# A change to a kernel

A Trainium2 kernel in raw Bass. Each change is traced through the code before it is run; then its result is given, and at the end why.

## The inputs

The reference program's inputs, by name, type and shape:

~~~text
x: float32 [2, 1024, 256]
cond_256: float32 [2, 64]
mask_SxS_bk1: bool [1024, 1024]
L0_cond_rms_w: float32 [256]
L0_cond_wg_W: float32 [256, 8]
L0_cond_wg_b: float32 [8]
L0_cond_gg_W: float32 [64, 8]
L0_cond_gg_b: float32 [8]
L0_cond_W1: float32 [8, 256, 512]
L0_cond_b1: float32 [8, 512]
L0_cond_W2: float32 [8, 512, 512]
L0_cond_b2: float32 [8, 512]
L0_cond_W3: float32 [8, 512, 256]
L0_cond_b3: float32 [8, 256]
L0_attn_Wqkv: float32 [256, 768]
L0_attn_bqkv: float32 [768]
L0_attn_Wg: float32 [256, 682]
L0_attn_bg: float32 [682]
L0_attn_Wu: float32 [256, 682]
L0_attn_bu: float32 [682]
L0_attn_Wd: float32 [682, 256]
L0_attn_bd: float32 [256]
L0_attn_g1: float32 [256]
L0_attn_b1: float32 [256]
L0_attn_g2: float32 [256]
L0_attn_b2: float32 [256]
L0_cond2_Wq: float32 [256, 256]
L0_cond2_Wk: float32 [256, 256]
L0_cond2_Wv: float32 [256, 256]
L0_cond2_Wo: float32 [256, 256]
L0_cond2_rms_scale: float32 [256]
L0_cond2_Wc: float32 [512, 64]
L0_cond2_bc: float32 [512]
L0_ffn_gate_w: float32 [16, 256]
L0_ffn_w_gate: float32 [16, 256, 128]
L0_ffn_w_up: float32 [16, 256, 128]
L0_ffn_w_down: float32 [16, 128, 256]
L0_ffn_sw_gate: float32 [256, 128]
L0_ffn_sw_up: float32 [256, 128]
L0_ffn_sw_down: float32 [128, 256]
~~~

## The kernel

This version passes the check below. Parts that the changes do not touch are left out, as marked.

~~~python
from contextlib import ExitStack
import concourse.bass as bass
from concourse import mybir
ALU = mybir.AluOpType
ACT = mybir.ActivationFunctionType
F32 = mybir.dt.float32
F32R = mybir.dt.float32r
BF16 = mybir.dt.bfloat16
I32 = mybir.dt.int32
U32 = mybir.dt.uint32
U8 = mybir.dt.uint8
AX = mybir.AxisListType
P = 128
GT = 512
ET = 256
PASSES = ((0, 0), (0, 1), (1, 0))
# ... lines 17 to 19 left out
        self.eng, self.sem, self.base, self.k = eng, sem, 0, 0
    def on(self, eng):
        self.eng = eng
        return self
    def link(self, ins):
        self.k += 1
        ins.then_inc(self.sem, 1)
        self.eng.wait_ge(self.sem, self.base + self.k)
def adaln_block(nc, d, out):
    T, D = d["x"].shape
    B = d["cond"].shape[0]
    S = T // B
    C = d["cond"].shape[1]
    NT, KC, G = T // P, D // P, T // GT
    TG = GT // P
    NB = NT // B
    E1, _, M1 = d["W1"].shape
    MC = M1 // P
# ... lines 38 to 40 left out
    E2, _, H2 = d["w_gate"].shape
    HD = 16
    NH = D // HD
    HC = NH // KC
    VW = HD + 2
    LW = D + 2
    QT = S // P
    with ExitStack() as ctx:
        def sem(name):
            return ctx.enter_context(nc.semaphore(name))
        def sb(name, shape, dt=F32):
            return ctx.enter_context(nc.sbuf_tensor(name, shape, dt))
        psum = ctx.enter_context(nc.psum_tensor("psum", [P, 8, GT], F32))
        ps = [psum[:, i, :] for i in range(8)]
        ident = sb("ident", [P, P])
        act_hi = sb("act_hi", [P, KC, T], F32R)
        act_lo = sb("act_lo", [P, KC, T], F32R)
        actT = (act_hi, act_lo)
        y = sb("y", [P, NT, D])
        TILES = 2 * T // ET + 2 * (E1 - 2) + 2
        LONG = (TILES + T // ET) * ET
        x_rows = nc.dram_tensor("x_rows", [LONG, D], F32, kind="Internal").ap()
        y_rows = nc.dram_tensor("y_rows", [LONG, D], F32, kind="Internal").ap()
        top2 = sb("top2", [P, NT, 8])
        place = sb("place", [P, NT, 2], U32)
        tiles = sb("tiles", [P, 3, E1], I32)
        dve_chain = Chain(None, sem("dve_chain"))
        turned, hi_done, lo_done = sem("tr_turned"), sem("tr_hi"), sem("tr_lo")
        turns_done = [0]
# ... lines 70 to 75 left out
                def _(pe):
                    for u in range(KC * G):
                        k, g = u % KC, u // KC
                        if u >= 4:
                            pe.wait_ge(lo_done, n0 + u - 3)
                        for j in range(TG):
                            t = pe.transpose(ps[u % 4][:, j * P:(j + 1) * P],
                                             src[:, g * TG + j, k * P:(k + 1) * P], ident[:, :])
                        t.then_inc(turned, 1)
                @block.scalar
                def _(act):
                    for u in range(KC * G):
                        k, g = u % KC, u // KC
                        act.wait_ge(turned, n0 + u + 1)
                        act.activation(act_hi[:, k, g * GT:(g + 1) * GT], ps[u % 4][:, :],
                                       ACT.Copy).then_inc(hi_done, 1)
                @block.vector
                def _(dve):
                    for u in range(KC * G):
                        k, g = u % KC, u // KC
                        sl = slice(g * GT, (g + 1) * GT)
                        dve.wait_ge(hi_done, n0 + u + 1)
                        dve.tensor_tensor(act_lo[:, k, sl], ps[u % 4][:, :], act_hi[:, k, sl],
                                          ALU.subtract).then_inc(lo_done, 1)
        def norm_rows(chain, act_req, act_ack, n_done, var_ap, tmp, eps, scale=1.0):
# ... lines 101 to 113 left out
                def sbl(name, shape, dt=F32):
                    return st.enter_context(nc.sbuf_tensor(name, shape, dt))
# ... lines 116 to 291 left out
        def stage_experts1():
            win, wsp = [sem(f"e1_win{n}") for n in range(3)], sem("e1_wsplit")
# ... lines 294 to 305 left out
            with ExitStack() as st:
                def sbl(name, shape, dt=F32):
                    return st.enter_context(nc.sbuf_tensor(name, shape, dt))
# ... lines 309 to 315 left out
                rawb, bias = sbl("e1_rawb", [P, 2, MC]), sbl("e1_bias", [P, 2, 2, MC])
                rawb3, bias3 = sbl("e1_rawb3", [P, D]), sbl("e1_bias3", [P, 2, D])
                block = st.enter_context(nc.Block())
                def experts(eng, between, step):
                    def turn(t, last):
                        for par in range(2):
                            e = bass.ds(2 * t + par, 1)
                            count = eng.value_load(tiles[0:1, 0, e], min_val=2, max_val=T // ET)
                            first = eng.value_load(tiles[0:1, 1, e], min_val=0, max_val=TILES - 3)
# ... lines 325 to 332 left out
                    first = eng.value_load(tiles[0:1, 1, E1 - 1:E1], min_val=0, max_val=TILES - 3)
# ... lines 334 to 339 left out
                def _(sp):
                    def load_weights(e):
                        for n, (name, (o, o_end, c)) in enumerate(zip(("W1", "W2", "W3"), PARTS)):
                            src = d[name].rearrange("e (c p) n -> p e c n", p=P)[:, bass.ds(e, 1), :, :]
# ... lines 344 to 369 left out
                def _(pe):
# ... lines 371 to 377 left out
                    def hidden(wt, o, kc, src, n, half):
                        for m in range(MC):
# ... lines 380 to 382 left out
                            bank = ps[c // 2][:, (c % 2) * ET:(c % 2 + 1) * ET]
# ... lines 384 to 412 left out
                def _(act):
# ... lines 414 to 418 left out
                    def step(n, par, par3, at):
# ... lines 420 to 422 left out
                        for c in range(CH):
# ... lines 424 to 428 left out
                            act.activation(u[:, c // 2, c % 2, :], ps[c // 2][:, (c % 2) * ET:(c % 2 + 1) * ET],
                                           ACT.Relu, bias=bias[:, par, c // MC, c % MC:c % MC + 1]).then_inc(evac, 1)
# ... lines 431 to 434 left out
                def _(pool):
# ... lines 436 to 442 left out
                    first = pool.value_load(tiles[0:1, 1, E1 - 1:E1], min_val=0, max_val=TILES - 3)
                    with pool.Fori(first + count + 1, LONG // ET) as n:
                        pool.dma_start(rows(y_rows, n), tile4(nobody)).then_inc(unused, 16)
                    def step(n, par, par3, _):
                        for c in range(CP):
# ... lines 448 to 450 left out
                            pool.tensor_tensor(h[1][:, k:k + 2, :], u[:, c, :, :], h[0][:, k:k + 2, :],
                                               ALU.subtract).then_inc(h_s, 1)
# ... lines 453 to 457 left out
                def _(dve):
# ... lines 459 to 461 left out
                    def split_weights(par, e, n):
# ... lines 463 to 469 left out
                        dve.tensor_tensor(w[par][1][:, o:o_end], raw[:, o:o_end], w[par][0][:, o:o_end],
                                          ALU.subtract).then_inc(wsp, 1)
                    def rows_lo(n):
                        dve.wait_ge(xhi, n + 1)
                        dve.tensor_tensor(xs[1][:, :, :], ps[5][:, :].rearrange("p (k t) -> p k t", k=KC),
                                          xs[0][:, :, :], ALU.subtract).then_inc(xsp, 1)
                    def hi(n, c):
                        h = (h1, h2)[c // (CP // 2)]
                        k = 2 * (c % (CP // 2))
                        dve.wait_ge(evac, (n + 1) * CH + 2 * c + 2)
                        dve.tensor_copy(h[0][:, k:k + 2, :], u[:, c, :, :]).then_inc(h_hi, 1)
                    def output(n, par3):
                        dve.wait_ge(o_ps, n + 1)
                        dve.wait_ge(stored, (n + 1) * 16)
                        dve.tensor_tensor(yo[:, :, :], ps[4][:, :].rearrange("p (j d) -> p j d", j=TT),
                                          bias3[:, par3, :].unsqueeze(1).to_broadcast([P, TT, D]),
                                          ALU.add).then_inc(o_add, 1)
                    def step(n, par, par3, at):
                        def next_weights(part):
                            if at is not None and not (at[2] and at[1]):
                                if part == 0:
                                    ch.base, ch.k = before + (2 * at[0] + at[1]) * 5, 0
                                split_weights(1 - par, 2 * at[0] + at[1] + 1, part)
                        for c in range(CP // 2):
                            hi(n, c)
                        next_weights(0)
                        output(n, par3)
                        rows_lo(n + 1)
                        next_weights(1)
                        for c in range(CP // 2, CP):
                            hi(n, c)
                        next_weights(2)
                    for n in range(3):
                        split_weights(0, 0, n)
                    before = ch.k
                    rows_lo(0)
# ... lines 506 to 607 stand in the diff
                        pool.memset(kt_s[p_][0][:, 2 * D:2 * D + 2].bitcast(F32), 0.0).then_inc(ones, 1)
                        pool.memset(kt_s[p_][1][:, 2 * D:2 * D + 2].bitcast(F32), 0.0).then_inc(ones, 1)
# ... lines 610 to 654 stand in the diff
                last = dve.bn_stats(stats[:, i, :], src[:, i, :])
            ch.link(last)
            for i in range(NT):
                last = dve.bn_aggr(mv[:, i, :], stats[:, i, :])
            ch.link(last)
            norm_rows(ch, req, ack, n_done, mv[:, :, 1], rstd[:, :], eps)
            for i in range(NT):
                last = dve.tensor_scalar(src[:, i, :], src[:, i, :], mv[:, i, 0:1], rstd[:, i:i + 1],
                                         ALU.subtract, ALU.mult)
            ch.link(last)
# ... lines 665 to 709 stand in the diff
            h32d, ops, used = sem("ff_h32"), sem("ff_ops"), sem("ff_used")
            req, ack, gin = sem("ff_req"), sem("ff_ack"), sem("ff_gin")
            padded = sem("ff_padded")
            with ExitStack() as st:
                def sbl(name, shape, dt=F32):
                    return st.enter_context(nc.sbuf_tensor(name, shape, dt))
                raw = sbl("ff_raw", [P, KC, F])
                wg = [sbl(f"ff_wg{h}", [P, KC, FC * P], F32R) for h in "hl"]
                wu = [sbl(f"ff_wu{h}", [P, KC, FC * P], F32R) for h in "hl"]
                wd = [sbl(f"ff_wd{h}", [P, FC, D], F32R) for h in "hl"]
                bg, bu = sbl("ff_bg", [P, FC]), sbl("ff_bu", [P, FC])
                sl_sb, h32 = sbl("ff_silusb", [P, 2, GT]), sbl("ff_h32sb", [P, 2, GT])
                hh = [sbl(f"ff_h{h}", [P, FC, GT], F32R) for h in "hl"]
                gb = sbl("ff_gb", [P, 3, D])
                stats, mv, rstd = sbl("ff_stats", [P, NT, 6]), sbl("ff_mv", [P, NT, 2]), sbl("ff_rstd", [P, NT])
                block = st.enter_context(nc.Block())
                @block.sync
                def _(sp):
                    sp.wait_ge(padded, 2)
                    sp.dma_start(raw[:, :, :], d["Wg"].rearrange("(k p) n -> p k n", p=P)).then_inc(w_in, 16)
                    for v, s_ in ((bg, "bg"), (bu, "bu")):
                        sp.dma_start(v[:, 0:FC - 1], d[s_ + "_cols"]).then_inc(gin, 16)
                        sp.dma_start(v[0:FR, FC - 1:FC], d[s_][(FC - 1) * P:F].rearrange("(p a) -> p a", a=1), allow_slow_non_contiguous=True).then_inc(gin, 16)
                    for n, name in enumerate(("g2", "be2", "bd")):
                        sp.dma_start(gb[:, n, :], d[name].partition_broadcast(P)).then_inc(gin, 16)
                    sp.wait_ge(wsp, 1)
                    sp.dma_start(raw[:, :, :], d["Wu"].rearrange("(k p) n -> p k n", p=P)).then_inc(w_in, 16)
                    sp.wait_ge(wsp, 2)
                    rawd = raw[:, :, :].rearrange("p k n -> p (k n)")
                    sp.dma_start(rawd[:, 0:(FC - 1) * D].rearrange("p (c n) -> p c n", n=D),
                                 d["Wd"][0:(FC - 1) * P].rearrange("(c p) n -> p c n", p=P)).then_inc(w_in, 16)
                    sp.wait_ge(wsp, 3)
                    sp.dma_start(rawd[0:FR, 0:D], d["Wd"][(FC - 1) * P:F]).then_inc(w_in, 16)
                @block.tensor
                def _(pe):
                    def up(s):
                        g, m = s // FC, s % FC
                        for v, (wt, bank) in enumerate(((wg, ps[s % 2]), (wu, ps[2 + s % 2]))):
                            if s == 0:
                                pe.wait_ge(wsp, v + 1)
# ... lines 750 to 756 left out
                    def down(g):
                        if g == 0:
                            pe.wait_ge(wsp, 4)
# ... lines 760 to 776 left out
                def _(act):
                    act.wait_ge(gin, 16 * 7)
                    for s in range(G * FC):
# ... lines 780 to 783 left out
                        act.activation(sl_sb[:, s % 2, :], ps[s % 2][:, :], ACT.Silu,
                                       bias=bg[:, m:m + 1]).then_inc(sil, 1)
# ... lines 786 to 788 left out
                def _(pool):
                    pool.memset(bg[:, FC - 1:FC], 0.0).then_inc(padded, 1)
                    pool.memset(bu[:, FC - 1:FC], 0.0).then_inc(padded, 1)
                    for s in range(G * FC):
                        m = s % FC
                        pool.wait_ge(hhi, s + 1)
                        pool.tensor_tensor(hh[1][:, m, :], h32[:, s % 2, :], hh[0][:, m, :],
                                           ALU.subtract).then_inc(hsp, 1)
# ... lines 797 to 840 left out
        def stage_residual():
            xin, radd = [sem(f"re_x{g}") for g in range(G)], sem("re_add")
            with ExitStack() as st:
# ... lines 844 to 846 left out
                def _(sp):
                    for g in range(G):
                        sp.dma_start(xk[:, g * TG:(g + 1) * TG, :], x_tok[:, g * TG:(g + 1) * TG, :]).then_inc(xin[g], 16)
                @block.vector
                def _(dve):
                    for g in range(G):
                        sl = slice(g * TG, (g + 1) * TG)
                        dve.wait_ge(xin[g], 16)
                        dve.tensor_tensor(y[:, sl, :], y[:, sl, :], xk[:, sl, :], ALU.add).then_inc(radd, 1)
        def stage_project(kT, v_tok, n_live, live_at, mbias, pen, onesb, identb):
            w_in, wsp = sem("pj_win"), sem("pj_wsplit")
            qps, qhi, qlo, vps, vev = (sem(f"pj_{x}") for x in ("qps", "qhi", "qlo", "vps", "vev"))
            m_in, cnt_in, cnt_ps, mready, cset = (sem(f"pj_{x}") for x in ("min", "cntin", "cntps", "mready", "cset"))
            with ExitStack() as st:
                def sbl(name, shape, dt=F32):
                    return st.enter_context(nc.sbuf_tensor(name, shape, dt))
# ... lines 863 to 867 left out
                cnt, rc, keys = sbl("pj_cnt", [P, QT]), sbl("pj_rc", [P, QT]), sbl("pj_keys", [P, QT])
# ... lines 869 to 873 left out
                def _(sp):
                    for n, name in enumerate(("WqT", "WkT", "WvT")):
                        sp.dma_start(raw[:, n, :, :], d[name].rearrange("(k p) n -> p k n", p=P)).then_inc(w_in, 16)
                    sp.dma_start(m32[:, :, :], d["mask"].rearrange("(q p) t -> p q t", p=P)).then_inc(m_in, 16)
                @block.gpsimd
                def _(pool):
                    pool.memset(one[:, :], 1.0).then_inc(cset, 1)
                    pool.iota(rank[:, :], pattern=[[1, QT]], base=0, channel_multiplier=0,
                              allow_small_or_imprecise_dtypes=True).then_inc(cset, 1)
# ... lines 883 to 909 left out
                def _(act):
                    for u in range(2 * KC * G):
                        m, g = u // G % KC, u % G
                        dst = (qp, kT)[u // (KC * G)][0]
                        act.wait_ge(qps, u + 1)
                        act.activation(dst[:, m, g * GT:(g + 1) * GT], ps[u % 4][:, :], ACT.Copy).then_inc(qhi, 1)
                    for i in range(NT):
                        act.wait_ge(vps, i + 1)
                        act.activation(v_tok[:, i, :], ps[4 + i % 3][:, 0:D], ACT.Copy).then_inc(vev, 1)
                @block.vector
                def _(dve):
# ... lines 921 to 924 left out
                    for u in range(2 * KC * G):
                        m, g = u // G % KC, u % G
                        hi, lo = (qp, kT)[u // (KC * G)]
# ... lines 928 to 955 left out
        def stage_attention(kT, v_tok, n_live, live_at, mbias, pen, identb):
# ... lines 957 to 960 left out
            with ExitStack() as st:
                def sbl(name, shape, dt=F32):
                    return st.enter_context(nc.sbuf_tensor(name, shape, dt))
# ... lines 964 to 1109 left out
                def _(dve):
# ... lines 1111 to 1114 left out
                    LAG = 4
# ... lines 1116 to 1165 left out
                def sbl(name, shape, dt=F32):
                    return st.enter_context(nc.sbuf_tensor(name, shape, dt))
# ... lines 1168 to 1177 left out
                def _(sp):
                    sp.dma_start(raw[:, :, :], d["WoT"].rearrange("(k p) n -> p k n", p=P)).then_inc(w_in, 16)
                    sp.dma_start(wc[:, :], d["WcT"]).then_inc(cin, 16)
                    sp.dma_start(cT[:, :], d["condT"]).then_inc(cin, 16)
                    sp.dma_start(bc[:, :], d["bc"].partition_broadcast(P)).then_inc(cin, 16)
                    sp.dma_start(rs[:, :], d["rms_scale"].partition_broadcast(P)).then_inc(cin, 16)
# ... lines 1184 to 1232 left out
        def stage_gate2(xc, comb):
            names = ("gin", "sq", "gate_rows", "gps", "gsp", "lps", "ein", "eout", "isq", "iroot")
            gin, sq, r1, gps, gsp, lps, ein, eout, isq, iroot = (sem(f"g2_{x}") for x in names)
            with ExitStack() as st:
                def sbl(name, shape, dt=F32):
                    return st.enter_context(nc.sbuf_tensor(name, shape, dt))
# ... lines 1239 to 1246 left out
                def _(sp):
                    sp.dma_start(gw[:, :], d["gate_w"]).then_inc(gin, 16)
# ... lines 1249 to 1306 left out
        def stage_experts2(comb):
            names = ("wsp", "dve", "hps", "sil", "h32", "hhi", "hsp", "ops", "used", "out")
            win = [sem(f"e2_win{n}") for n in range(2)]
            wsp, dch, hps, sil, h32d, hhi, hsp, ops, used, stored = (sem(f"e2_{x}") for x in names)
            LAG = 2
# ... lines 1312 to 1316 left out
            with ExitStack() as st:
                def sbl(name, shape, dt=F32):
                    return st.enter_context(nc.sbuf_tensor(name, shape, dt))
# ... lines 1320 to 1325 left out
                def _(sp):
                    def load(e, slot):
                        for name, o, c, n in (("w_gate", 0, KC, H2), ("w_up", OU, KC, H2), ("w_down", OD, 1, D)):
                            src = d[name].rearrange("e (c p) n -> p e c n", p=P)[:, bass.ds(e, 1), :, :]
# ... lines 1330 to 1399 left out
                def _(pool):
                    def body(s, step, *_):
                        if s is None:
                            return
                        pool.wait_ge(hhi, step + 1)
                        pool.tensor_tensor(hh[1][:, s % HS, :], h32[:, s % 2, :], hh[0][:, s % HS, :],
                                           ALU.subtract).then_inc(hsp, 1)
                    hidden_steps(pool, body)
                @block.vector
                def _(dve):
                    dve.nop().then_inc(h32d, 2)
                    dve.nop().then_inc(used, 4)
                    def split(par, loads, ch):
                        dve.wait_ge(win[par], 48 * loads)
                        ch.link(dve.tensor_copy(w[par][0][:, :], raw[:, par, :]))
                        dve.tensor_tensor(w[par][1][:, :], raw[:, par, :], w[par][0][:, :], ALU.subtract).then_inc(wsp, 1)
# ... lines 1416 to 1418 left out
                    def body(s, step, out_s, t, last_turn):
                        if s is not None:
# ... lines 1421 to 1424 left out
                            dve.tensor_tensor(h32[:, s % 2, :], ps[2 + s % 2][:, :], sl_sb[:, s % 2, :],
                                              ALU.mult).then_inc(h32d, 1)
                            dve.wait_ge(h32d, step + 3)
                            dve.tensor_copy(hh[0][:, s % HS, :], h32[:, s % 2, :]).then_inc(hhi, 1)
                        if out_s is not None:
                            g = out_s % G
                            first = (step - LAG) * TG
                            for j in range(TG):
                                i = g * TG + j
                                dve.wait_ge(ops, first + j + 1)
                                dve.wait_ge(used, first + 1)
                                dve.scalar_tensor_tensor(out=y[:, i, :], in0=ps[4 + j][:, 0:D],
                                                         scalar=comb[:, i, bass.ds(2 * t + out_s // G, 1)],
                                                         in1=y[:, i, :], op0=ALU.mult, op1=ALU.add).then_inc(used, 1)
                            if g == G - 1 and s is not None:
                                par = out_s // G
                                if not (last_turn and par):
                                    chains[par].base, chains[par].k = t + 1, 0
                                    split(par, t + 2, chains[par])
# ... lines 1444 to 1455 stand in the diff
        v_tok = sb("v_tok", [P, NT, D])
        with ExitStack() as st:
            def sbm(name, shape, dt=F32):
                return st.enter_context(nc.sbuf_tensor(name, shape, dt))
            kT = [sbm(f"kT{h}", [P, KC, T], F32R) for h in "hl"]
            mbias = sbm("mbias", [P, QT, S], BF16)
            n_live, live_at = sbm("n_live", [P, 1], I32), sbm("live_at", [P, 8], I32)
            pen, identb = sbm("pen", [P, QT]), sbm("identb", [P, P], BF16)
            stage_project(kT, v_tok, n_live, live_at, mbias, pen, None, identb)
            stage_attention(kT, v_tok, n_live, live_at, mbias, pen, identb)
        transpose_stage(v_tok)
        comb = sb("comb", [P, NT, E2 + 1])
# ... lines 1468 to 1509 left out
~~~

## The check

Each version is built for the chip and then run in the instruction-level simulator with its race detector on. The run must end, and the outputs must be finite and agree with the reference within bounds. A version can fail by a data race, a semaphore race, a deadlock, NaN or inf, wrong values, a read of memory that it has not written, or a refusal by the build. The simulator fills memory that was never written with NaN and refuses most reads of bytes that still belong to an earlier tile. The race detector takes semaphore waits and drains, with what follows from them, as order. Queue order serves between TensorE's matmuls and transposes, except in the row-tile case below; on another engine it does not order a compute instruction's write after an earlier compute instruction's read, whatever the distance. It also counts as data races, when nothing orders them, two engines on one PSUM bank and 32-partition quadrant, reads included; two matmuls from different row tiles of one tiling mode into one bank and quadrant; and two Pool instructions in which different Q7 cores both read or both write the same 16 partitions, the cores being counted from each operand's start partition. A wait on an engine's compute instruction covers its earlier compute instructions. Most reads of SBUF or PSUM bytes last written under another tensor's name are refused, padding included.

## Change 1, to the kernel above

~~~diff
--- before.py
+++ after.py
@@ -506,102 +506,196 @@
                     dve.wait_ge(zeroed, 5)
                     n = experts(dve, lambda *_: None, step)
                     output(n, 1)
-        def stage_combine():
-            gathered, added = [sem(f"co_in{g}") for g in range(G)], sem("co_add")
-            with ExitStack() as st:
-                two = st.enter_context(nc.sbuf_tensor("co_two", [P, NT, 2, D], F32))
-                block = st.enter_context(nc.Block())
-                @block.gpsimd
-                def _(pool):
-                    for i in range(NT):
-                        for n in range(2):
-                            pool.indirect_dma_start(
-                                out=two[:, i, n, :], out_offset=None, in_=y_rows,
-                                in_offset=bass.IndirectOffsetOnAxis(ap=place[:, i, n:n + 1], axis=0))\
-                                .then_inc(gathered[i // TG], 16)
-                @block.vector
-                def _(dve):
-                    for g in range(G):
-                        dve.wait_ge(gathered[g], 16 * 2 * TG)
-                        for i in range(g * TG, (g + 1) * TG):
-                            dve.tensor_scalar(y[:, i, :], two[:, i, 0, :], top2[:, i, 0:1], None,
-                                              ALU.mult).then_inc(added, 1)
-                        dve.wait_ge(added, (g + 1) * TG)
-                        for i in range(g * TG, (g + 1) * TG):
-                            dve.scalar_tensor_tensor(out=y[:, i, :], in0=two[:, i, 1, :], scalar=top2[:, i, 1:2],
-                                                     in1=y[:, i, :], op0=ALU.mult, op1=ALU.add)
         def weights_split(dve, ch, pairs, done):
             for raw, hi, lo in pairs:
                 ch.link(dve.tensor_copy(hi, raw))
                 dve.tensor_tensor(lo, raw, hi, ALU.subtract).then_inc(done, 1)
-        def stage_linear_attention():
-            kvh = [ctx.enter_context(nc.sbuf_tensor(f"la_kv{h}", [P, B, KC, LW], F32R)) for h in "hl"]
-            w_in, wsp = sem("la_win"), sem("la_wsplit")
-            qps, qu, qm, qe = sem("la_qps"), sem("la_qu"), sem("la_qm"), sem("la_qe")
-            kps, kt, ke, ks = sem("la_kps"), sem("la_kt"), sem("la_ke"), sem("la_ks")
-            kvps, kvs, ones = sem("la_kvps"), sem("la_kvs"), sem("la_ones")
+        def norm_root(chain, req, var_ap, tmp, eps, scale=1.0):
+            chain.eng.tensor_scalar(tmp, var_ap, scale, eps, ALU.mult, ALU.add).then_inc(req, 1)
+        def stage_linear_attention(qp):
+            gathered = [sem(f"la_in{g}") for g in range(G)]
+            w_in, wsp, ones, gin = sem("la_win"), sem("la_wsplit"), sem("la_ones"), sem("la_gin")
+            half, summed = sem("la_half"), sem("la_summed")
+            qps, qact, qsum, qhi = sem("la_qps"), sem("la_qact"), sem("la_qsum"), sem("la_qhi")
+            kps, kt, ke, ksum, khi = sem("la_kps"), sem("la_kt"), sem("la_ke"), sem("la_ksum"), sem("la_khi")
+            qlo, klo = [sem(f"la_qlo{n}") for n in range(2)], [sem(f"la_klo{n}") for n in range(2)]
+            kvps, kvdone, nps, nuse = sem("la_kvps"), sem("la_kvdone"), sem("la_nps"), sem("la_nuse")
+            rreq, root, normed = sem("la_rreq"), sem("la_root"), sem("la_normed")
+            n0 = turns_done[0]
+            turns_done[0] += 2 * KC * G
             with ExitStack() as st:
                 def sbl(name, shape, dt=F32):
                     return st.enter_context(nc.sbuf_tensor(name, shape, dt))
+                two = sbl("la_two", [P, NT, 2, D])
                 raw = sbl("la_raw", [P, KC, 3 * D])
                 w = [sbl(f"la_w{h}", [P, KC, 3 * D], F32R) for h in "hl"]
                 bq, bkv = sbl("la_bq", [P, KC]), sbl("la_bkv", [P, 2 * D])
-                qu_sb, qe_sb = sbl("la_qusb", [P, 2, GT]), sbl("la_qesb", [P, 2, GT])
-                kv32, kme = sbl("la_kv32", [P, 2, 2 * D]), sbl("la_kme", [P, 2, D])
+                qe_sb, qr_sb = sbl("la_qesb", [P, 2, GT]), sbl("la_qrsb", [P, 2, GT])
+                KS = 3
+                kv32, ke_sb = sbl("la_kv32", [P, KS, 2 * D]), sbl("la_kesb", [P, KS, D])
                 kt_s = [[sbl(f"la_kt{p}{h}", [P, 2 * D + 2], F32R) for h in "hl"] for p in range(2)]
+                kvh = [sbl(f"la_kv{h}", [P, B, KC, LW], F32R) for h in "hl"]
+                den = sbl("la_den", [P, NT])
+                stats, mv, rstd = sbl("la_stats", [P, NT, 6]), sbl("la_mv", [P, NT, 2]), sbl("la_rstd", [P, NT])
+                gb = sbl("la_gb", [P, 2, D])
                 block = st.enter_context(nc.Block())
                 NQ = KC * G
+                OL = NB // TG
+                KLAG = 2
+                order = []
+                for i in range(-1, NT):
+                    if i == -1:
+                        order += [("t", k) for k in range(KC)]
+                    elif i % TG == 0:
+                        order += [("q", i // TG * KC + k) for k in range(KC)]
+                    if i >= 0 and i % TG == 1 and i // TG + 1 < G:
+                        order += [("t", (i // TG + 1) * KC + k) for k in range(KC)]
+                    if i >= NT - TG:
+                        order += [("o", (i - NT + TG) * 2 + k) for k in range(2)]
+                order += [("o", NB + k) for k in range(NB)] + [("r", k) for k in range(NQ)]
+                assert B == 2 and NB == 2 * TG
+                bank_of = {u: ps[(0, 1, 2, 7)[n % 4]] for n, u in enumerate(order)}
+                before = {u: order[n - 4] for n, u in enumerate(order) if n >= 4}
+                def low_parts(eng, sems, n, total):
+                    eng.wait_ge(sems[n // (total // 2)], n % (total // 2) + 1)
+                def query_lo(eng, n):
+                    m, sl = split_at(n)
+                    eng.wait_ge(qhi, n + 1)
+                    eng.tensor_tensor(qp[1][:, m, sl], qr_sb[:, n % 2, :], qp[0][:, m, sl],
+                                      ALU.subtract).then_inc(qlo[n // (NQ // 2)], 1)
+                def keys_lo(eng, i):
+                    eng.wait_ge(khi, i + 1)
+                    eng.tensor_tensor(kt_s[i % 2][1][:, 0:2 * D], kv32[:, i % KS, :], kt_s[i % 2][0][:, 0:2 * D],
+                                      ALU.subtract).then_inc(klo[i // (NT // 2)], 1)
                 @block.sync
                 def _(sp):
                     sp.dma_start(raw[:, :, :], d["Wqkv"].rearrange("(k p) n -> p k n", p=P)).then_inc(w_in, 16)
                     sp.dma_start(bq[:, :], d["bq_cols"]).then_inc(w_in, 16)
                     sp.dma_start(bkv[:, :], d["bqkv"][D:3 * D].partition_broadcast(P)).then_inc(w_in, 16)
+                    for n, name in enumerate(("g1", "be1")):
+                        sp.dma_start(gb[:, n, :], d[name].partition_broadcast(P)).then_inc(gin, 16)
                 @block.tensor
                 def _(pe):
-                    pe.wait_ge(wsp, 1)
-                    for n in range(NQ):
-                        m, g = n % KC, n // KC
-                        if n >= 2:
-                            pe.wait_ge(qu, n - 1)
-                        for i, (k, (a, b)) in enumerate((k, p) for k in range(KC) for p in PASSES):
-                            last = pe.matmul(ps[n % 2][:, :], w[a][:, k, m * P:(m + 1) * P],
-                                             actT[b][:, k, g * GT:(g + 1) * GT], start=i == 0, stop=i == 3 * KC - 1)
-                        last.then_inc(qps, 1)
+                    def take(u):
+                        if u in before:
+                            kind, n = before[u]
+                            if kind in "tr":
+                                pe.wait_ge(lo_done, n0 + n + 1 + (NQ if kind == "r" else 0))
+                            elif kind == "q":
+                                pe.wait_ge(qact, n + 1)
+                            else:
+                                pe.wait_ge(nuse, n + 1)
+                        return bank_of[u]
+                    def turn(kind, g):
+                        pe.wait_ge((summed, normed)[kind == "r"], g + 1)
+                        for k in range(KC):
+                            bank = take((kind, g * KC + k))
+                            for j in range(TG):
+                                last = pe.transpose(bank[:, j * P:(j + 1) * P],
+                                                    y[:, g * TG + j, k * P:(k + 1) * P], ident[:, :])
+                            last.then_inc(turned, 1)
+                    def query(g):
+                        pe.wait_ge(lo_done, n0 + (g + 1) * KC)
+                        for m in range(KC):
+                            bank = take(("q", g * KC + m))
+                            for i, (k, (a, b)) in enumerate((k, p) for k in range(KC) for p in PASSES):
+                                last = pe.matmul(bank, w[a][:, k, m * P:(m + 1) * P],
+                                                 actT[b][:, k, g * GT:(g + 1) * GT], start=i == 0, stop=i == 3 * KC - 1)
+                            last.then_inc(qps, 1)
                     def project(i):
                         if i >= 2:
                             pe.wait_ge(kt, i - 1)
                         for n, (k, (a, b)) in enumerate((k, p) for k in range(KC) for p in PASSES):
-                            last = pe.matmul(ps[2 + i % 2][:, :], actT[a][:, k, i * P:(i + 1) * P],
+                            last = pe.matmul(ps[3 + i % 2], actT[a][:, k, i * P:(i + 1) * P],
                                              w[b][:, k, D:3 * D], start=n == 0, stop=n == 3 * KC - 1)
                         last.then_inc(kps, 1)
-                    project(0)
-                    for i in range(NT):
-                        if i + 1 < NT:
-                            project(i + 1)
-                        pe.wait_ge(ks, i + 1)
-                        b0, first, fin = i // NB, i % NB == 0, i % NB == NB - 1
+                    def keys_values(i):
+                        low_parts(pe, klo, i, NT)
+                        b, first, fin = i // NB, i % NB == 0, i % NB == NB - 1
                         if i == 0:
                             pe.wait_ge(ones, 6)
+                        if b and first:
+                            pe.wait_ge(kvdone, b)
                         for c in range(KC):
-                            for n, (a, b) in enumerate(PASSES):
-                                last = pe.matmul(ps[4 + 2 * (b0 % 2) + c][:, 0:LW], kt_s[i % 2][a][:, c * P:(c + 1) * P],
-                                                 kt_s[i % 2][b][:, D:D + LW], start=first and n == 0,
+                            for n, (p_, q_) in enumerate(PASSES):
+                                last = pe.matmul(ps[5 + c][:, 0:LW], kt_s[i % 2][p_][:, c * P:(c + 1) * P],
+                                                 kt_s[i % 2][q_][:, D:D + LW], start=first and n == 0,
                                                  stop=fin and n == 2)
                         last.then_inc(kvps, 1)
+                    def output(i):
+                        if i % NB == 0:
+                            pe.wait_ge(kvdone, i // NB + 1)
+                            low_parts(pe, qlo, (i // NB + 1) * OL * KC - 1, NQ)
+                        bank = take(("o", i))
+                        for n, (c, (a, b)) in enumerate((c, p) for c in range(KC) for p in PASSES):
+                            last = pe.matmul(bank[:, 0:LW], qp[a][:, c, i * P:(i + 1) * P],
+                                             kvh[b][:, i // NB, c, :], start=n == 0, stop=n == 3 * KC - 1)
+                        last.then_inc(nps, 1)
+                    turn("t", 0)
+                    pe.wait_ge(wsp, 1)
+                    for i in range(NT):
+                        if i % TG == 0:
+                            query(i // TG)
+                        project(i)
+                        if i >= KLAG:
+                            keys_values(i - KLAG)
+                        if i % TG == 1 and i // TG + 1 < G:
+                            turn("t", i // TG + 1)
+                        if i >= NT - TG:
+                            for k in range(2):
+                                output((i - NT + TG) * 2 + k)
+                    for i in range(NT - KLAG, NT):
+                        keys_values(i)
+                    for i in range(NB, NT):
+                        output(i)
+                    for g in range(G):
+                        turn("r", g)
+                def turned_bank(n):
+                    return bank_of[("t", n) if n < NQ else ("r", n - NQ)]
+                def split_at(n):
+                    return n % KC, slice(n // KC % G * GT, (n // KC % G + 1) * GT)
                 @block.scalar
                 def _(act):
-                    act.wait_ge(w_in, 48)
-                    for n in range(NQ):
+                    def halves(g):
+                        act.wait_ge(gathered[g], 16 * 2 * TG)
+                        for i in range(g * TG, (g + 1) * TG):
+                            act.activation(y[:, i, :], two[:, i, 0, :], ACT.Copy, scale=top2[:, i, 0:1]).then_inc(half, 1)
+                    def hi(n):
+                        k, sl = split_at(n)
+                        act.wait_ge(turned, n0 + n + 1)
+                        act.activation(act_hi[:, k, sl], turned_bank(n), ACT.Copy).then_inc(hi_done, 1)
+                    def query(n):
                         act.wait_ge(qps, n + 1)
                         if n >= 2:
-                            act.wait_ge(qe, n - 1)
-                        act.activation(qu_sb[:, n % 2, :], ps[n % 2][:, :], ACT.Identity,
-                                       bias=bq[:, n % KC:n % KC + 1]).then_inc(qu, 1)
-                        act.wait_ge(qm, 2 * n + 1)
-                        act.activation(qe_sb[:, n % 2, :], qe_sb[:, n % 2, :], ACT.Exp).then_inc(qm, 1)
-                    for i in range(NT):
-                        act.wait_ge(ke, 2 * i + 1)
-                        act.activation(kme[:, i % 2, :], kme[:, i % 2, :], ACT.Exp).then_inc(ke, 1)
+                            low_parts(act, qlo, n - 2, NQ)
+                        act.activation(qe_sb[:, n % 2, :], bank_of["q", n], ACT.Exp,
+                                       bias=bq[:, n % KC:n % KC + 1])
+                        act.activation(qr_sb[:, n % 2, :], bank_of["q", n], ACT.Relu,
+                                       bias=bq[:, n % KC:n % KC + 1]).then_inc(qact, 1)
+                    def keys(i):
+                        act.wait_ge(kt, i + 1)
+                        if i >= KS:
+                            act.wait_ge(ksum, i - KS + 1)
+                        act.activation(ke_sb[:, i % KS, :], kv32[:, i % KS, 0:D], ACT.Exp).then_inc(ke, 1)
+                    act.wait_ge(w_in, 48)
+                    halves(0)
+                    for k in range(KC):
+                        hi(k)
+                    for i in range(NT):
+                        g = i // TG
+                        if i % TG == 0:
+                            for k in range(KC):
+                                query(g * KC + k)
+                        keys(i)
+                        if i % TG == 1 and g + 1 < G:
+                            halves(g + 1)
+                            for k in range(KC):
+                                hi((g + 1) * KC + k)
+                    for g in range(G):
+                        act.wait_ge(rreq, g + 1)
+                        act.activation(rstd[:, g * TG:(g + 1) * TG], rstd[:, g * TG:(g + 1) * TG], ACT.Sqrt).then_inc(root, 1)
+                    for k in range(NQ):
+                        hi(NQ + k)
                 @block.gpsimd
                 def _(pool):
                     for p_ in range(2):
@@ -610,45 +704,132 @@
                     pool.wait_ge(ones, 4)
                     for p_ in range(2):
                         pool.memset(kt_s[p_][0][:, 2 * D:2 * D + 1].bitcast(F32), 1.0).then_inc(ones, 1)
+                    for i in range(NT):
+                        for n in range(2):
+                            pool.indirect_dma_start(
+                                out=two[:, i, n, :], out_offset=None, in_=y_rows,
+                                in_offset=bass.IndirectOffsetOnAxis(ap=place[:, i, n:n + 1], axis=0))\
+                                .then_inc(gathered[i // TG], 16)
+                    for i in range(NT // 2, NT):
+                        if i % TG == 0:
+                            for n in range(i // TG * KC, (i // TG + 1) * KC):
+                                query_lo(pool, n)
+                        keys_lo(pool, i)
                 @block.vector
                 def _(dve):
                     ch = dve_chain.on(dve)
+                    def combine(g):
+                        dve.wait_ge(half, (g + 1) * TG)
+                        for i in range(g * TG, (g + 1) * TG):
+                            last = dve.scalar_tensor_tensor(out=y[:, i, :], in0=two[:, i, 1, :], scalar=top2[:, i, 1:2],
+                                                            in1=y[:, i, :], op0=ALU.mult, op1=ALU.add)
+                        last.then_inc(summed, 1)
+                    def lo(n):
+                        k, sl = split_at(n)
+                        dve.wait_ge(hi_done, n0 + n + 1)
+                        dve.tensor_tensor(act_lo[:, k, sl], turned_bank(n), act_hi[:, k, sl],
+                                          ALU.subtract).then_inc(lo_done, 1)
+                    def query(n):
+                        m, sl = split_at(n)
+                        dve.wait_ge(qact, n + 1)
+                        dve.scalar_tensor_tensor(out=qr_sb[:, n % 2, :], in0=qe_sb[:, n % 2, :], scalar=1.0,
+                                                 in1=qr_sb[:, n % 2, :], op0=ALU.min, op1=ALU.add).then_inc(qsum, 1)
+                        dve.wait_ge(qsum, n + 1)
+                        dve.tensor_copy(qp[0][:, m, sl], qr_sb[:, n % 2, :]).then_inc(qhi, 1)
+                        if n < NQ // 2:
+                            query_lo(dve, n)
+                    def bias(i):
+                        dve.wait_ge(kps, i + 1)
+                        if i >= KS:
+                            low_parts(dve, klo, i - KS, NT)
+                        dve.tensor_tensor(kv32[:, i % KS, :], ps[3 + i % 2], bkv[:, :], ALU.add).then_inc(kt, 1)
+                    def keys(i):
+                        s_ = i % KS
+                        dve.wait_ge(ke, i + 1)
+                        ch.link(dve.tensor_scalar(kv32[:, s_, 0:D], kv32[:, s_, 0:D], 0.0, None, ALU.max))
+                        dve.scalar_tensor_tensor(out=kv32[:, s_, 0:D], in0=ke_sb[:, s_, :], scalar=1.0,
+                                                 in1=kv32[:, s_, 0:D], op0=ALU.min, op1=ALU.add).then_inc(ksum, 1)
+                        dve.wait_ge(ksum, i + 1)
+                        if i >= 2:
+                            dve.wait_ge(kvps, i - 1)
+                        dve.tensor_copy(kt_s[i % 2][0][:, 0:2 * D], kv32[:, s_, :]).then_inc(khi, 1)
+                        if i < NT // 2:
+                            keys_lo(dve, i)
+                    def finish(b):
+                        dve.wait_ge(kvps, (b + 1) * NB)
+                        for c in range(KC):
+                            ch.link(dve.tensor_copy(kvh[0][:, b, c, :], ps[5 + c][:, 0:LW]))
+                            last = dve.tensor_tensor(kvh[1][:, b, c, :], ps[5 + c][:, 0:LW], kvh[0][:, b, c, :], ALU.subtract)
+                        last.then_inc(kvdone, 1)
+                    def output(i):
+                        bank = bank_of["o", i]
+                        dve.wait_ge(nps, i + 1)
+                        ch.link(dve.tensor_scalar(den[:, i:i + 1], bank[:, D:D + 1], 1e-6, None, ALU.add))
+                        ch.link(dve.reciprocal(den[:, i:i + 1], den[:, i:i + 1]))
+                        dve.scalar_tensor_tensor(out=y[:, i, :], in0=bank[:, 0:D], scalar=den[:, i:i + 1],
+                                                 in1=y[:, i, :], op0=ALU.mult, op1=ALU.add).then_inc(nuse, 1)
+                        dve.wait_ge(nuse, i + 1)
+                        ch.link(dve.bn_stats(stats[:, i, :], y[:, i, :]))
+                        ch.link(dve.bn_aggr(mv[:, i, :], stats[:, i, :]))
+                        if i % TG == TG - 1:
+                            sl = slice(i + 1 - TG, i + 1)
+                            norm_root(ch, rreq, mv[:, sl, 1], rstd[:, sl], 1e-5)
+                    def norm(g):
+                        norm_group(ch, y, g, mv, rstd, gb, root, g + 1).then_inc(normed, 1)
                     dve.wait_ge(w_in, 48)
                     weights_split(dve, ch, [(raw[:, :, :], w[0][:, :, :], w[1][:, :, :])], wsp)
-                    for n in range(NQ):
-                        m, g = n % KC, n // KC
-                        sl = slice(g * GT, (g + 1) * GT)
-                        dve.wait_ge(qu, n + 1)
-                        dve.tensor_scalar(qe_sb[:, n % 2, :], qu_sb[:, n % 2, :], 0.0, None, ALU.min).then_inc(qm, 1)
-                        dve.wait_ge(qm, 2 * n + 2)
-                        ch.link(dve.scalar_tensor_tensor(out=qu_sb[:, n % 2, :], in0=qu_sb[:, n % 2, :], scalar=0.0,
-                                                         in1=qe_sb[:, n % 2, :], op0=ALU.max, op1=ALU.add))
-                        ch.link(dve.tensor_copy(qp[0][:, m, sl], qu_sb[:, n % 2, :]))
-                        dve.tensor_tensor(qp[1][:, m, sl], qu_sb[:, n % 2, :], qp[0][:, m, sl],
-                                          ALU.subtract).then_inc(qe, 1)
-                        dve.wait_ge(qe, n + 1)
-                    for i in range(NT):
-                        s_ = i % 2
-                        dve.wait_ge(kps, i + 1)
-                        dve.tensor_tensor(kv32[:, s_, :], ps[2 + s_][:, :], bkv[:, :], ALU.add).then_inc(kt, 1)
-                        dve.wait_ge(kt, i + 1)
-                        dve.tensor_scalar(kme[:, s_, :], kv32[:, s_, 0:D], 0.0, None, ALU.min).then_inc(ke, 1)
-                        dve.wait_ge(ke, 2 * i + 2)
-                        ch.link(dve.scalar_tensor_tensor(out=kv32[:, s_, 0:D], in0=kv32[:, s_, 0:D], scalar=0.0,
-                                                         in1=kme[:, s_, :], op0=ALU.max, op1=ALU.add))
-                        if i >= 2:
-                            dve.wait_ge(kvps, i - 1)
-                        ch.link(dve.tensor_copy(kt_s[s_][0][:, 0:2 * D], kv32[:, s_, :]))
-                        dve.tensor_tensor(kt_s[s_][1][:, 0:2 * D], kv32[:, s_, :], kt_s[s_][0][:, 0:2 * D],
-                                          ALU.subtract).then_inc(ks, 1)
-                        dve.wait_ge(ks, i + 1)
-                    for b in range(B):
-                        dve.wait_ge(kvps, (b + 1) * NB)
-                        for c in range(KC):
-                            bank = ps[4 + 2 * (b % 2) + c][:, 0:LW]
-                            ch.link(dve.tensor_copy(kvh[0][:, b, c, :], bank))
-                            ch.link(dve.tensor_tensor(kvh[1][:, b, c, :], bank, kvh[0][:, b, c, :], ALU.subtract))
-            return kvh
+                    combine(0)
+                    for k in range(KC):
+                        lo(k)
+                    for i in range(NT):
+                        g = i // TG
+                        if i % TG == 0:
+                            for k in range(KC):
+                                query(g * KC + k)
+                        bias(i)
+                        if i:
+                            keys(i - 1)
+                        if i == NB + 3:
+                            finish(0)
+                        if i % TG == 1 and g + 1 < G:
+                            combine(g + 1)
+                            for k in range(KC):
+                                lo((g + 1) * KC + k)
+                        if i > NT - TG:
+                            for k in range(2):
+                                output((i - NT + TG - 1) * 2 + k)
+                    keys(NT - 1)
+                    for k in range(2):
+                        output(NB - 2 + k)
+                    finish(1)
+                    dve.wait_ge(gin, 32)
+                    for g in range(OL):
+                        norm(g)
+                    for i in range(NB, NT):
+                        output(i)
+                        if i % TG == TG - 1:
+                            for k in range(KC):
+                                lo(NQ + (i // TG - OL) * KC + k)
+                    for g in range(OL, G):
+                        norm(g)
+                    for k in range(OL * KC, NQ):
+                        lo(NQ + k)
+        def norm_group(ch, src, g, mv, rstd, gb, root, n_root, extra=None):
+            dve = ch.eng
+            sl = slice(g * TG, (g + 1) * TG)
+            dve.wait_ge(root, n_root)
+            ch.link(dve.reciprocal(rstd[:, sl], rstd[:, sl]))
+            for i in range(g * TG, (g + 1) * TG):
+                last = dve.tensor_scalar(src[:, i, :], src[:, i, :], mv[:, i, 0:1], rstd[:, i:i + 1],
+                                         ALU.subtract, ALU.mult)
+            ch.link(last)
+            row = lambda n: gb[:, n, :].unsqueeze(1).to_broadcast([P, TG, D])
+            ch.link(dve.tensor_tensor(src[:, sl, :], src[:, sl, :], row(0), ALU.mult))
+            last = dve.tensor_tensor(src[:, sl, :], src[:, sl, :], row(1), ALU.add)
+            if extra is not None:
+                ch.link(last)
+                last = dve.tensor_tensor(src[:, sl, :], src[:, sl, :], extra[:, sl, :], ALU.add)
+            return last
         def layer_norm(ch, dve, act_sems, src, stats, mv, rstd, gb, n_done, eps=1e-5):
             req, ack = act_sems
             for i in range(NT):
@@ -665,45 +846,6 @@
             for n, op in enumerate((ALU.mult, ALU.add)):
                 ch.link(dve.tensor_tensor(src[:, :, :], src[:, :, :],
                                           gb[:, n, :].unsqueeze(1).to_broadcast([P, NT, D]), op))
-        def stage_linear_out(kvh):
-            nps, nuse = sem("lo_ps"), sem("lo_used")
-            req, ack, gin = sem("lo_req"), sem("lo_ack"), sem("lo_gin")
-            with ExitStack() as st:
-                def sbl(name, shape, dt=F32):
-                    return st.enter_context(nc.sbuf_tensor(name, shape, dt))
-                den = sbl("lo_den", [P, NT])
-                stats, mv, rstd = sbl("lo_stats", [P, NT, 6]), sbl("lo_mv", [P, NT, 2]), sbl("lo_rstd", [P, NT])
-                gb = sbl("lo_gb", [P, 2, D])
-                block = st.enter_context(nc.Block())
-                @block.sync
-                def _(sp):
-                    for n, name in enumerate(("g1", "be1")):
-                        sp.dma_start(gb[:, n, :], d[name].partition_broadcast(P)).then_inc(gin, 16)
-                @block.tensor
-                def _(pe):
-                    for i in range(NT):
-                        if i >= 4:
-                            pe.wait_ge(nuse, i - 3)
-                        for n, (c, (a, b)) in enumerate((c, p) for c in range(KC) for p in PASSES):
-                            last = pe.matmul(ps[i % 4][:, 0:LW], qp[a][:, c, i * P:(i + 1) * P],
-                                             kvh[b][:, i // NB, c, :], start=n == 0, stop=n == 3 * KC - 1)
-                        last.then_inc(nps, 1)
-                @block.scalar
-                def _(act):
-                    act.wait_ge(req, 1)
-                    act.activation(rstd[:, :], rstd[:, :], ACT.Sqrt).then_inc(ack, 1)
-                @block.vector
-                def _(dve):
-                    ch = dve_chain.on(dve)
-                    for i in range(NT):
-                        dve.wait_ge(nps, i + 1)
-                        ch.link(dve.tensor_scalar(den[:, i:i + 1], ps[i % 4][:, D:D + 1], 1e-6, None, ALU.add))
-                        ch.link(dve.reciprocal(den[:, i:i + 1], den[:, i:i + 1]))
-                        dve.scalar_tensor_tensor(out=y[:, i, :], in0=ps[i % 4][:, 0:D], scalar=den[:, i:i + 1],
-                                                 in1=y[:, i, :], op0=ALU.mult, op1=ALU.add).then_inc(nuse, 1)
-                    dve.wait_ge(nuse, NT)
-                    dve.wait_ge(gin, 32)
-                    layer_norm(ch, dve, (req, ack), y, stats, mv, rstd, gb, 1)
         def stage_feed_forward():
             w_in, wsp = sem("ff_win"), sem("ff_wsplit")
             hps, sil, hsp, hhi = sem("ff_hps"), sem("ff_silu"), sem("ff_hsplit"), sem("ff_hhi")
@@ -1444,12 +1586,8 @@
                     hidden_steps(dve, body)
         stage_gate1()
         stage_experts1()
-        stage_combine()
         qp = [sb(f"qp{h}", [P, KC, T], F32R) for h in "hl"]
-        transpose_stage(y)
-        kvh = stage_linear_attention()
-        stage_linear_out(kvh)
-        transpose_stage(y)
+        stage_linear_attention(qp)
         stage_feed_forward()
         stage_residual()
         transpose_stage(y)
~~~

### Trace

1. The diff in order.
 - `stage_combine` is removed. Its gather and weighted sum move into the new stage (buffer `two`, semaphores `gathered`, `half`, `summed`).
 - `norm_root` is added.
 - `stage_linear_attention(qp)` is rewritten: `bank_of`/`before` rotate PSUM banks 0, 1, 2, 7; banks 3 and 4 serve `project`; banks 5 and 6 serve `keys_values`. There are `KS = 3` slots for `kv32`/`ke_sb` and `KLAG = 2`. New semaphores include `qact`, `qlo`, `klo`, `kvdone` and `normed`.
 - Pool gains the gathers and half of the low parts.
 - `norm_group` is added.
 - `stage_linear_out` is removed, its work folded in (`nps`, `nuse`, `rreq`, `root`).
 - The call list drops two `transpose_stage(y)` calls and passes `qp` in.

2. Sizes. `GT = 512` and `P = 128` give TG = 4. The assert `B == 2 and NB == 2 * TG` gives NB = 8, NT = 16, G = 4. `ps[4][:, :].rearrange("p (j d) -> p j d", j=TT)` with 256-row tiles suggests D = 256, so KC = 2 and NQ = 8; `project` then fills exactly one bank of 512 columns.

3. Combine. Can the halves be read early? Each `gathered[g]` receives 8 DMAs of 16, and ACT waits `16 * 2 * TG` = 128, the full total. The Trainium skill's DMA page says only the full increment shows that the data landed. DVE waits `half` (g+1)*4 and so inherits the gather order before it reads `two[:, i, 1, :]`. The in-place update of `y` follows the ACT write. Closed.

4. Bank rotation. `order` is t0 t1 q0 q1 t2 t3 q2 q3 t4 t5 q4 q5 t6 t7 q6 q7 o0..o15 r0..r7. PE issues in that same order. q0 has index 2, bank 2; q2 has index 6, bank 2, and waits `qact` 1, which the second of the two ACT reads raises. o0, index 16, bank 0, follows t6 and waits `lo_done` n0+7. r0, index 32, follows o12 and waits `nuse` 13. r4 follows r0 and waits n0+9. Each wait names the last reader of its bank. Closed.

5. Query slots. Is `qr_sb[n % 2]` overwritten while still being read? ACT `query(2)` waits `qlo[0]` 1. That increment follows `qhi`, which follows `qsum`, so both reads of slot 0 have finished. For n = 6 the wait is `qlo[1]` 1, raised by Pool. Each of the two `qlo` semaphores has one incrementing engine, so their counts are not mixed. Closed.

6. Key slots. `bias(3)` reuses slot 0 and waits `klo[0]` 1; `bias(11)` waits `klo[1]` 1, which Pool raises in `keys_lo(8)` after `khi` 9. `keys(2)` rewrites `kt_s[0]` only after `kvps` 1. `ke_sb` reuse at i = 3 waits `ksum` 1. Reuse is ordered in all these places.

7. First trips of the key pipeline. PE trip 0 runs `query(0)`, `project(0)` (kps 1). Trip 1 runs `project(1)` (kps 2) and turn 1. Trip 2 runs `project(2)` after `kt` 1, then `keys_values(0)`, which needs `klo[0]` 1 from DVE `keys(0)` in DVE trip 1. DVE trip 1 needs only kps 2. Progress holds.

8. Middle trip: does batch 1 start on banks 5 and 6 without a cycle? The PE lines are
 `project(i)`
 `if i >= KLAG: keys_values(i - KLAG)`
 and inside, `if b and first: pe.wait_ge(kvdone, b)`.
 - PE trip 9: `project(9)` gives kps 10; `keys_values(7)` gives kvps 8.
 - PE trip 10: `project(10)` waits `kt` 9 and gives kps 11. Then `keys_values(8)`: b = 8 // 8 = 1, first is true, `klo[1]` 1 is awaited, then `kvdone` >= 1.
 - `kvdone` is raised only by `finish`, and `finish(0)` stands under `if i == NB + 3`, that is DVE trip 11.

9. What must DVE pass before `finish(0)`? Trip 10 passes: `bias(10)` needs kps 11, present; `keys(9)` needs `kvps` 8, present. Trip 11 runs `bias(i)` first: `dve.wait_ge(kps, i + 1)` is kps >= 12. The twelfth increment comes from `project(11)`, in PE trip 11. PE is still in trip 10, inside `keys_values(8)`, waiting on `kvdone` 1. DVE never gets past `bias(11)` to `finish(0)`.

10. Could anything else break this cycle? `kps` is incremented only by `project`, once per call, so it stands at 11. `kvdone` is incremented only by `last.then_inc(kvdone, 1)` in `finish`; the other call, `finish(1)`, comes after the loop. Neither engine's program order offers another path: both waits block their queues. ACT reaches `keys(11)`, needing `kt` 12, and stops too. Pool completes `keys_lo(9)` and then waits `khi` 11, which DVE would raise only after `bias(11)`. The cycle is complete on every schedule.

11. Remaining places, briefly. `output` and the `r` turns come after the stall. SBUF growth: `two` is 32 KiB per partition, while the former block already held one of that size; the other additions are some tens of KiB at most, and the printed tensors do not near 208 KiB. The ACT copy with `scale=top2[...]` is a per-partition pointer, which the Trainium skill's ScalarE page lists as legal for an ACTIVATE. Pool's compute operands are all SBUF: `query_lo` and `keys_lo` touch no PSUM.

12. Does a race come sooner? Banks 3 and 4 are handed over by `kt`, banks 5 and 6 by `kvps`/`kvdone`, and `act_hi`/`act_lo` by `hi_done`/`lo_done`. None of the reached accesses stands unordered.

13. Weighing. The reuse waits traced hold, while the mutual wait of PE in `keys_values(8)` on `kvdone` 1 and DVE in `bias(11)` on `kps` 12 is certain and independent of timing. The forecast is that the run hangs in the new stage.

Verdict before the run: it deadlocks (chance of passing: 3 in 100).

### Result

The version deadlocked.

~~~text
DeadlockException: Deadlock detected!
simulate(): machine quiescent with 48 timeline(s) still parked — deadlock:
  core 0 I-3712: parked on SemWait { wait: SyncWait { sync_type: semaphore, id: 167, ant_name: Some("la_kvdone"), wait_mode: sem_ge_imm, wait_value: Some(1), wait_reg: None }, receive_overhead_ns: 29 }
  core 0 I-3731: parked on Device
~~~

## Trying a fix

Steps 8 to 10 found it: I-3712 is the tensor wait on `la_kvdone` 1 in `keys_values(8)`. `finish(0)` belongs in trip `NB + KLAG`. A second cycle follows: `lo(NQ)` precedes `output(12)`, while `r0` needs `nuse` 13 and its ACT `hi` needs `rreq` 4.

~~~diff
--- before.py
+++ after.py
@@ -790,5 +790,5 @@
                         if i:
                             keys(i - 1)
-                        if i == NB + 3:
+                        if i == NB + KLAG:
                             finish(0)
                         if i % TG == 1 and g + 1 < G:
@@ -808,7 +808,6 @@
                     for i in range(NB, NT):
                         output(i)
-                        if i % TG == TG - 1:
-                            for k in range(KC):
-                                lo(NQ + (i // TG - OL) * KC + k)
+                    for k in range(OL * KC):
+                        lo(NQ + k)
                     for g in range(OL, G):
                         norm(g)
~~~

Trip 10 needs `kps` 11 and `kvps` 8, both raised before the tensor engine waits for `kvdone`. All outputs now precede `lo(8)` to `lo(11)`, so `nuse` 13 to 16 and `rreq` 4 arrive; `r4` to `r7` then find `lo_done` n0+9 to n0+12. The order of `lo` calls and all counts stay unchanged. What remains is a race or a numerical fault in the tail, which no run has yet reached, or in left-out lines. Chance of passing: 88 in 100.

The patched version passed the check.

The run confirms that both waits are now met and that the reworked tail gives values within bounds; the patched version was not run on a chip. The patch cures the fault. Neither hunk was tested alone. It moves only `lo(NQ)` and `lo(NQ + 1)` behind outputs 12 to 15; `lo(NQ + 2)` and `lo(NQ + 3)` already stood after `output(15)`. For the first fault, `finish(0)` placed before `bias(11)` in trip 11 would serve too, since it needs only `kvps` 8.

## Why change 1 failed

The rule comes from the code: an engine cannot meet a wait with an increment that is queued behind its own wait for the waiting engine, when what it waits for is itself queued behind the waiting engine's wait. Before the change, `ps[4 + 2 * (b0 % 2) + c]` gave each batch its own banks, so batch 1 needed no hand-over. The outputs and the second transposition of `y` stood in separate stages, so no `lo` stood between two outputs. A chip would hang too, as none of these semaphores can rise.

The trace in hindsight. The forecast was right. Steps 8 to 10 decided it, and their recounts hold. Step 7 is false: "DVE trip 1 needs only kps 2"; `keys(0)` there also waits for `ke` 1 from ACT, which follows `kt` 1, and later in that trip `combine(1)` waits for `half` 8 and `lo(2)` and `lo(3)` for `hi_done`. The step needs `keys(0)` and, for turn 1, `combine(1)`; ACT raises `half` 8 after `kt` 2, so progress still holds. Step 4 noted that r0 waits for `nuse` 13 but tested only bank reuse, and step 11 left the r turns untraced, so the second cycle through `lo(NQ)` was missed. Step 2 took D from a left-out TT, though `project` into one bank supports 256. The first run settles the hang at `la_kvdone` and says nothing on the later lines; the patched version ran through them, but with both cycles removed at once, so the second rests on the code alone.

To carry over. When a change adds or moves a wait between engines that run a software pipeline, such as a hand-over of PSUM banks between two batches, compare the trip in which the consumer waits with the trip in which the other engine signals, counting what that engine must first receive. Repeat this for every later phase whose order differs between engines.
